# A change to a kernel

A Trainium2 kernel in raw Bass. Each change is traced through the code before it is run; then its result is given, and at the end why.

## The inputs

The reference program's inputs, by name, type and shape:

~~~text
L0_attn_x: float32 [1, 4096, 256]
L0_attn_Wq: float32 [256, 256]
L0_attn_bq: float32 [256]
L0_attn_Wk: float32 [2, 256, 256]
L0_attn_bk: float32 [2, 256]
L0_attn_Wv: float32 [2, 256, 256]
L0_attn_bv: float32 [2, 256]
L0_attn_Wo: float32 [256, 256]
L0_attn_bo: float32 [256]
L0_attn_ln_g: float32 [256]
L0_attn_ln_b: float32 [256]
L0_ffn_gate_w: float32 [256, 8]
L0_ffn_bias: float32 [8]
L0_ffn_up_w: float32 [8, 256, 1024]
L0_ffn_up_b: float32 [8, 1024]
L0_ffn_down_w: float32 [8, 1024, 256]
L0_ffn_down_b: float32 [8, 256]
L0_ffn_sw_up: float32 [256, 1024]
L0_ffn_sb_up: float32 [1024]
L0_ffn_sw_down: float32 [1024, 256]
L0_ffn_sb_down: float32 [256]
L0_c: float32 [1, 256]
L0_wmod: float32 [256, 1536]
~~~

## The kernel

This version passes the check below. Parts that the changes do not touch are left out, as marked.

~~~python
from contextlib import ExitStack
import concourse.bass as bass
from concourse import mybir
ALU = mybir.AluOpType
ACT = mybir.ActivationFunctionType
F32 = mybir.dt.float32
F32R = mybir.dt.float32r
BF16 = mybir.dt.bfloat16
U32 = mybir.dt.uint32
I32 = mybir.dt.int32
AX = mybir.AxisListType
P = 128
N, C = 4096, 256
NT = N // P
# ... lines 15 to 19 left out
E, TOPK = 8, 2
INNER = 4 * C
MK = INNER // P
TR = 2 * P
# ... lines 24 to 29 stand in the diff
SLOT = 4 * CK * INNER
EPS_LN, EPS = 1e-5, 1e-6
HALF = 512
SRAW = 229312 - 2 * CK * INNER * 4
class Map:
    def __init__(self, nc, start):
        self.nc, self.at = nc, start
# ... lines 37 to 44 left out
def adaln_block(nc, x, Wq, bq, Wk, bk, Wv, bv, Wo, bo, ln_g, ln_b, gate_w, gate_b, up_w, up_b,
# ... lines 46 to 48 left out
    sem = lambda name: ctx.enter_context(nc.semaphore(name))
    sx = nc.dram_tensor("shared_part", (N, 2 * C), F32, kind="Internal").ap()
    sx_half = sx.rearrange("n (a c) -> (n a) c", c=C)
# ... lines 52 to 55 left out
    waited = sem("waited")
    def wait(eng, semaphore, value):
        eng.wait_ge(semaphore, value)
        if not isinstance(value, int):
            eng.sem_inc(waited, 1)
# ... lines 61 to 74 left out
    keep = Map(nc, -(-nc.sbuf_base // 64) * 64)
# ... lines 76 to 78 left out
    X = keep("X", [P, NT, C], F32)
# ... lines 80 to 84 left out
    gate_fb = keep("gate_fb", [P, C], F32)
# ... lines 86 to 89 left out
    rowf = keep("rowf", [P, ETL], F32)
    nomf = keep("nomf", [P, ETL], F32)
    run = keep("run", [P, E], F32)
    expo = keep("expo", [P, 2, 128], F32)
    iota_e = keep("iota_e", [P, E], F32)
    reg_e = keep("reg_e", [P, E], F32)
    etab = keep("etab", [P, ETL], I32)
    ktab = keep("ktab", [P, ETL], I32)
# ... lines 98 to 103 stand in the diff
    su = att("su", [P, 2, CK, INNER], F32R)
    sd = att("sd", [P, 2, MK, C], F32R)
    wo_at = att.at
    wo = att("wo", [P, 2, CK, C], F32R)
# ... lines 108 to 154 left out
    b2 = Map(nc, after_q)
# ... lines 156 to 194 left out
    later = lambda g, n: not isinstance(g, int) or g >= n
# ... lines 196 to 200 left out
    with ExitStack() as mem, nc.Block() as block:
# ... lines 202 to 239 left out
        def _(pool):
            step = [0]
            def link(ins):
                step[0] += 1
                ins.then_inc(pool0, 1)
                pool.wait_ge(pool0, step[0])
# ... lines 246 to 256 left out
            for k in range(CK):
                ins = nc.gpsimd.affine_select(out=eye2[:, k], in_=eye2[:, k], compare_op=ALU.not_equal, fill=1.0,
# ... lines 259 to 319 left out
            def split(n):
                a, k, h = n // 4, n // 2 % 2, n % 2
                at = slice(h * INNER // 2, (h + 1) * INNER // 2)
                src = sraw[:, a, k, at]
# ... lines 324 to 337 left out
        def _(act):
# ... lines 339 to 342 left out
            def normal(g, t):
# ... lines 344 to 348 left out
                nc.scalar.activation(xn[:, g % XR, t, 0:C], X[:, n], ACT.Identity, bias=rs1[:, 3, n:n + 1],
                                     scale=rs1[:, 1, n:n + 1]).then_inc(xn_ok, 1)
            def high(g, k):
                act.wait_ge(tp1, 2 * g + k + 1)
                nc.scalar.copy(hT[:, g % 2, 0, k], psT[:, k]).then_inc(hi1, 1)
# ... lines 354 to 392 left out
            def scale_values():
                for i in range(KV):
                    act.wait_ge(v_eye, i + 1)
                    for k in range(CK):
                        nc.scalar.activation(wv[:, k, i * C:(i + 1) * C], wA[:, 3 + i, k], ACT.Copy,
                                             scale=s_col[:, k:k + 1]).then_inc(v_done, 1)
# ... lines 399 to 631 left out
        def _(dve):
# ... lines 633 to 665 left out
            def low(g, k):
                dve.wait_ge(hi1, 2 * g + k + 1)
                nc.vector.tensor_tensor(hT[:, g % 2, 1, k], psT[:, k], f32(hT[:, g % 2, 0, k]), ALU.subtract
                                        ).then_inc(lo1, 1)
# ... lines 670 to 686 left out
            def body(g, more):
# ... lines 688 to 697 left out
                def link(ins):
                    n[0] += 1
                    ins.then_inc(k_inv, 1)
                    dve.wait_ge(k_inv, INVERSE * g + n[0])
# ... lines 702 to 790 left out
    pf = b2("pf", [P, TG, TOPK], F32)
    post = b2("post", [P, 2, TG, TOPK], U32)
    dn = b2("dn", [P, 2, TG], F32)
# ... lines 794 to 799 stand in the diff
    upto = b2("upto", [P, E, E], F32)
    tsel = b2("tsel", [P, E, E], F32)
    tend = b2("tend", [P, E], F32)
# ... lines 803 to 806 left out
    gecm = tb("gecm", [P, ETL, E], F32)
    gej = tb("gej", [P, ETL, E], F32)
    tcmp = gej[:].rearrange("p j e -> p (j e)")[:, 0:E * NT // 2].rearrange("p (e t) -> p e t", e=E)
    tabf = b2("tabf", [P, 4, ETL], F32)
# ... lines 811 to 815 left out
    raw_up = raw("raw_up", [P, CK, INNER], F32)
    raw_dn = raw("raw_dn", [P, MK, C], F32)
    W = CK * INNER
    slot0, slot1 = Map(nc, q_at), Map(nc, phase)
    wup = [m(f"wup{i}", [P, 2, CK, INNER], F32R) for i, m in enumerate((slot0, slot1))]
    wdn = [m(f"wdn{i}", [P, 2, MK, C], F32R) for i, m in enumerate((slot0, slot1))]
    assert b2.at <= SRAW, (b2.at, SRAW)
    tb_c, tb_d, tb_pool, tab_ok, pad_st, db_in, up_in, dn_in, w_hi, w_ok = [sem(n) for n in (
        "tb_c", "tb_d", "tb_pool", "tab_ok", "pad_st", "db_in", "up_in", "dn_in", "w_hi", "w_ok")]
    bx = Map(nc, x_at)
    gx = bx("gx", [P, 2, 2, 2 * C], F32)
    fin = bx("fin", [P, 2, 2, C], F32)
    bs = bx("bs", [P, 2, C], F32)
    sm = bx("sm", [P, 2, C], F32)
    hin = bx("hin", [P, 2, 2, C], F32)
    meta = bx("meta", [P, 2, 2, META], F32)
    assert bx.at <= x_at + NT * C * 4
    h_in = [sem(f"h_in{i}") for i in range(2)]
    m_in = [sem(f"m_in{i}") for i in range(2)]
    def entry(eng, table, j, most):
        return eng.value_load(table[0:1, bass.ds(j, 1)], min_val=0, max_val=most)
    def load_rows(sp, row, u):
        sp.dma_start(hin[:, u], hs[bass.ds(row, TR), 0:C].rearrange("(h p) c -> p h c", p=P)).then_inc(h_in[u], 16)
    def load_tails(sp, row, u):
        sp.dma_start(meta[:, u], hs[bass.ds(row, TR), C:ROW].rearrange("(h p) c -> p h c", p=P)).then_inc(m_in[u], 16)
# ... lines 841 to 845 left out
    def split_hi(act, n, s, which=(0, 1)):
        for i in which:
            wait(act, (up_in, dn_in)[i], 16 * n + 16)
            src = (raw_up, raw_dn)[i][:].rearrange("p k n -> p (k n)")
            dst = (wup, wdn)[i][s][:, 0].rearrange("p k n -> p (k n)")
            for h in range(2):
                at = slice(h * W // 2, (h + 1) * W // 2)
                nc.scalar.copy(dst[:, at], src[:, at]).then_inc(w_hi, 1)
    def split_lo(dve, n, s, which=(0, 1)):
        for i in which:
            src = (raw_up, raw_dn)[i][:].rearrange("p k n -> p (k n)")
            hi, lo = [(wup, wdn)[i][s][:, a].rearrange("p k n -> p (k n)") for a in range(2)]
            for h in range(2):
                at = slice(h * W // 2, (h + 1) * W // 2)
                dve.wait_ge(w_hi, 4 * n + 2 * i + h + 1)
                ins = nc.vector.tensor_tensor(lo[:, at], src[:, at], f32(hi[:, at]), ALU.subtract)
            ins.then_inc(w_ok, 1)
# ... lines 863 to 879 left out
    with ExitStack() as mem, nc.Block() as block:
# ... lines 881 to 887 left out
        def _(pe):
            def body(g, q, att_on, ffn_on):
# ... lines 890 to 954 left out
                def rank():
                    pe.wait_ge(rt_oh, f + 1)
                    nc.tensor.matmul(psM[:, RANK:RANK + TG * E], tri[:], ohb[:].rearrange("p t e -> p (t e)"),
                                     start=True, stop=False, skip_group_check=True)
                    for t in range(TG - 1):
                        n = TG - 1 - t
                        nc.tensor.matmul(psM[:, RANK + (t + 1) * E:RANK + TG * E].rearrange("p (t e) -> p t e", e=E),
                                         one_b[:], ohb[:, t:t + 1].broadcast_to([P, n, E]), start=False,
                                         stop=(t == TG - 2), skip_group_check=True)
                    for t in range(TG):
                        mm = nc.tensor.matmul(psM[:, TOTAL:TOTAL + E], one_b[:], ohb[:, t], start=(t == 0),
                                              stop=(t == TG - 1))
                    mm.then_inc(rt_mm, 1)
                def up(m):
                    if later(f, 1) or m >= 2:
                        pe.wait_ge(u_g, MK * f + m - 1)
                    if m == 0:
                        pe.wait_ge(th_lo, 2 * f + 2)
                    n = 0
                    for k in range(CK):
                        for a, b in PASSES:
                            mm = nc.tensor.matmul(psU[:, m % 2], su[:, b, k, m * P:(m + 1) * P], h2T[:, r, a, k],
                                                  start=(n == 0), stop=(n == 5))
                            n += 1
                    mm.then_inc(u_mm, 1)
                def down(m):
                    pe.wait_ge(u_lo, MK * f + m + 1)
                    if m == 0 and later(f, 1):
                        pe.wait_ge(sh_ev, 2 * f)
                    for t in range(TG):
                        for n, (a, b) in enumerate(PASSES):
                            lhs = (ghi, glo)[a][:, m % 3, t * P:(t + 1) * P]
                            mm = nc.tensor.matmul(psY[:, t // 2, (t % 2) * C:(t % 2 + 1) * C], lhs, sd[:, b, m],
                                                  start=(m == 0 and t % 2 == 0 and n == 0),
                                                  stop=(m == MK - 1 and n == 2), skip_group_check=True)
                    mm.then_inc(d_mm, 1)
                def chunk(m):
                    if ffn_on:
                        if m < MK:
                            up(m)
                        if m >= 2:
                            down(m - 2)
# ... lines 997 to 1003 left out
                if att_on:
                    outs(1)
                chunk(1)
                if isinstance(g, int) and g == 0:
                    norms(3)
# ... lines 1009 to 1018 stand in the diff
                    turn_z(0)
                    turn_z(1)
                if ffn_on:
                    down(2)
                if att_on:
# ... lines 1024 to 1043 left out
        def _(act):
            def body(g, q, att_on, ffn_on):
                f, r = g - 1, 1 - q
                def high(mm, out, dst, k):
                    act.wait_ge(mm, 2 * g + k + 1)
                    nc.scalar.copy(dst[:, 0, k], psZ[:, k]).then_inc(out, 1)
# ... lines 1050 to 1058 left out
                def score():
                    act.wait_ge(gt_ev, f + 1)
                    nc.scalar.activation(sc[:], lg[:], ACT.Sigmoid).then_inc(gt_sc, 1)
                if not att_on:
# ... lines 1063 to 1069 stand in the diff
                    gelu(1)
                    score()
                    gelu(2)
                    gelu(3)
                if att_on:
# ... lines 1075 to 1079 left out
                if att_on and not (isinstance(g, int) and g == NG - 1):
                    g2 = g + 1
                    act.wait_ge(o_mm, 2 * g2)
                    src = qT[:, :, bass.ds(HALF * g2, HALF)]
                    nc.scalar.activation(q5[:], src, ACT.Identity, bias=expo[:, 0, 0:1]).then_inc(q_pre, 1)
# ... lines 1085 to 1094 left out
        def _(dve):
            def body(g, q, att_on, ffn_on):
# ... lines 1097 to 1106 left out
                first = isinstance(g, int) and g == 0
# ... lines 1108 to 1159 left out
                def low_g(m):
                    if ffn_on:
                        dve.wait_ge(u_hi, MK * f + m + 1)
                        nc.vector.tensor_tensor(glo[:, m % 3], gf[:, m % 2], f32(ghi[:, m % 3]), ALU.subtract
                                                ).then_inc(u_lo, 1)
                ROUTE = 20
                n = [0]
                def step(ins):
                    n[0] += 1
                    ins.then_inc(rt_dve, 1)
# ... lines 1170 to 1179 left out
                def best():
                    wait(dve, gt_sc, f + 1)
                    for t in range(TG):
                        step(nc.vector.max(mx[:, t], sc[:, t]))
# ... lines 1184 to 1194 stand in the diff
                    step(nc.vector.scalar_tensor_tensor(wt[:], mx[:, :, 0:TOPK], 0.1,
                                                        dn[:, 1].unsqueeze(2).broadcast_to([P, TG, TOPK]),
                                                        ALU.mult, ALU.mult))
                    if isinstance(f, int) and f == 0:
                        dve.wait_ge(h2_set, 1)
                    for k in range(TOPK):
                        last = nc.vector.tensor_tensor(wd[:, k], oh[:, k], wt[:, :, k:k + 1].broadcast_to([P, TG, E]),
# ... lines 1202 to 1206 left out
                def place():
# ... lines 1208 to 1212 left out
                    for k in range(TOPK):
                        nc.vector.tensor_tensor(rk2[:], rk[:], oh[:, k], ALU.mult).then_inc(pf_ok, 1)
                        dve.wait_ge(pf_ok, 2 * TOPK * f + 2 * k + 1)
                        nc.vector.tensor_reduce(pf[:, :, k], rk2[:], AX.X, ALU.add).then_inc(pf_ok, 1)
                        dve.wait_ge(pf_ok, 2 * TOPK * f + 2 * k + 2)
# ... lines 1218 to 1221 left out
                def shared_read(f):
                    dve.wait_ge(d_mm, MK * f + MK)
                    if later(f, 1):
                        dve.wait_ge(sh_st, 16 * f)
                    for h in range(2):
                        nc.vector.scalar_tensor_tensor(sh[:, 2 * h:2 * h + 2],
                                                       psY[:, h].rearrange("p (t c) -> p t c", c=C), 0.1,
                                                       sbd_row[:].unsqueeze(1).broadcast_to([P, 2, C]),
# ... lines 1230 to 1254 stand in the diff
                    gate_copy()
                out_stats(0)
                if ffn_on:
                    gate_read()
                    if later(f, 1):
# ... lines 1260 to 1292 left out
            def chain(ins):
                nn[0] += 1
                ins.then_inc(rq_ok, 1)
                dve.wait_ge(rq_ok, nn[0])
            tn = [0]
            def link(ins):
                tn[0] += 1
                ins.then_inc(tb_d, 1)
                dve.wait_ge(tb_d, tn[0])
            per_tile = lambda a: a.unsqueeze(1).broadcast_to([P, ETL, a.shape[-1]])
            def table_experts():
                dve.wait_ge(tb_c, 1)
                link(nc.vector.tensor_tensor(tcmp, run[:].unsqueeze(2).broadcast_to([P, E, NT // 2]), io_k[:], ALU.is_gt))
                link(nc.vector.tensor_reduce(ntl[:], tcmp, AX.X, ALU.add))
                link(nc.vector.tensor_tensor(tsel[:], upto[:], ntl[:].unsqueeze(1).broadcast_to([P, E, E]), ALU.mult))
                link(nc.vector.tensor_reduce(tend[:], tsel[:], AX.X, ALU.add))
                link(nc.vector.tensor_tensor(gecm[:], io_t[:].unsqueeze(2).broadcast_to([P, ETL, E]), per_tile(tend[:]),
                                             ALU.is_ge))
# ... lines 1311 to 1317 stand in the diff
                                             tend[:].unsqueeze(1).broadcast_to([P, E, E]), ALU.is_ge))
# ... lines 1319 to 1324 stand in the diff
                link(nc.vector.tensor_scalar(pari[:], ktab[:], 1, None, ALU.bitwise_and))
# ... lines 1326 to 1332 stand in the diff
                link(nc.vector.tensor_reduce(tabf[:, 2], gej[:, :, 0:E - 1], AX.X, ALU.add))
                link(nc.vector.scalar_tensor_tensor(nomf[:], io_t[:], float(TR), tabf[:, 2], ALU.mult, ALU.add))
# ... lines 1335 to 1349 stand in the diff
            pf_ok = sem("pf_ok")
            staggered(dve, body)
        @block.gpsimd
        def _(pool):
            def body(g, q, att_on, ffn_on):
# ... lines 1355 to 1364 left out
                def scatter():
# ... lines 1366 to 1368 left out
                    for t in range(TG):
                        for k in range(TOPK):
                            nc.gpsimd.indirect_dma_start(
                                out=hs[:, :], out_offset=bass.IndirectOffsetOnAxis(ap=post[:, r, t, k:k + 1], axis=0),
                                in_=h2[:, r, t], in_offset=None).then_inc(scat, 16)
# ... lines 1374 to 1384 left out
            def link(ins):
                n[0] += 1
                ins.then_inc(tb_pool, 1)
                wait(pool, tb_pool, n[0])
            link(nc.gpsimd.iota(io_t[:], [[1, ETL]], base=0, channel_multiplier=0,
# ... lines 1390 to 1395 stand in the diff
            link(nc.gpsimd.memset(prow[:], 0.0))
# ... lines 1397 to 1402 stand in the diff
            for e in range(E):
                sp.dma_start(hs[e * REG:e * REG + TR, :].rearrange("(h p) c -> p h c", p=P),
                             prow[:].unsqueeze(1).broadcast_to([P, 2, ROW])).then_inc(pad_st, 16)
            for g in range(NG):
                sp.dma_start(zero_v[:, TG * g:TG * g + TG, :], prow[:, 0:C].unsqueeze(1).broadcast_to([P, TG, C])
                             ).then_inc(zero_st, 16)
            for f in range(NG - 1):
                sp.wait_ge(sh_ev, 2 * f + 2)
                sp.dma_start(shd_v[:, bass.ds(TG * f, TG), :], sh[:]).then_inc(sh_st, 16)
                sp.wait_ge(x_ev, 2 * f + 2)
                sp.dma_start(xr_v[:, bass.ds(TG * f, TG), :], X[:, bass.ds(TG * f, TG), :]).then_inc(x_st, 16)
            sp.wait_ge(x_ev, 2 * NG)
            sp.dma_start(xr_v[:, TG * (NG - 1):NT, :], X[:, TG * (NG - 1):NT, :]).then_inc(x_st, 16)
            sp.wait_ge(tab_ok, 1)
            weights(sp, entry(sp, etab, 0, E - 1))
            sp.wait_ge(zero_st, 16 * NG)
            sp.wait_ge(x_st, 16 * NG)
            sp.wait_ge(scat, 16 * TG * TOPK * NG)
# ... lines 1421 to 1427 stand in the diff
    gu = b3("gu", [P, 2, 2, TR], F32)
    gTh = b3("gTh", [P, 2, MK, TR], F32R)
    gTl = b3("gTl", [P, 2, MK, TR], F32R)
    yc = b3("yc", [P, 2, C], F32)
    ys = b3("ys", [P, 2, 2, C], F32)
    top = b3("top", [P, 2, 2], F32)
    iota_h = b3("iota_h", [P, 2], F32)
    own = b3("own", [P, 2], F32)
    sec = b3("sec", [P, 2], F32)
    widx = b3("widx", [P, 2, 2], U32)
# ... lines 1438 to 1446 stand in the diff
    MC = MK // 2
    def tiles(eng, body, last=None):
        for j in range(4):
            body(j, j % 2, True, j // 2)
# ... lines 1451 to 1455 left out
        with ExitStack() as nest:
# ... lines 1457 to 1462 left out
            if last is not None:
                last(ET)
    def needed(eng, j):
        return eng.If_ne(eng.to_reg(entry(eng, stab, j, 2)), 2)
# ... lines 1467 to 1473 stand in the diff
        psE = mem.enter_context(nc.psum_tensor("psE", [P, 2, HALF], F32))
        @block.sync
        def _(sp):
# ... lines 1477 to 1481 left out
            def ahead(j):
                e = entry(sp, ntab, j, E - 1)
                k = entry(sp, ktab, j, E)
                with sp.If_ne(sp.to_reg(e), 0):
                    wait(sp, w_ok, 2 * k + 2)
                    weights(sp, e)
            def tails(j, u):
                row = entry(sp, rtab, j, E * REG - TR)
                if later(j, 2):
                    wait(sp, y_ok, 2 * j - 2)
                    wait(sp, s_ok, 2 * j - 2)
                load_tails(sp, row, u)
            def body(j, u, more, i):
                if isinstance(j, int) and j >= FULL:
# ... lines 1496 to 1508 stand in the diff
                pe.wait_ge(h_in[u], 16 * i + 16)
                if later(j, 1):
                    pe.wait_ge(ht_lo, j)
# ... lines 1512 to 1516 left out
            def up(j, u):
# ... lines 1518 to 1522 left out
                for s in range(2):
                    with pe.If_eq(pe.to_reg(slot), s):
                        pe.wait_ge(w_ok, 2 * k_exp + 1)
                        pe.wait_ge(ht_lo, j + 1)
                        for c in range(MC):
                            free(2 * c + 1)
                            for m in (2 * c, 2 * c + 1):
                                n = 0
                                for k in range(CK):
                                    for a, b in PASSES:
                                        mm = nc.tensor.matmul(psU[:, c, (m % 2) * TR:(m % 2 + 1) * TR],
                                                              wup[s][:, a, k, m * P:(m + 1) * P], eT[:, u, b, k],
# ... lines 1535 to 1541 stand in the diff
                    with pe.If_eq(pe.to_reg(slot), s):
                        if more:
                            turn_h(j + 2, u, i + 1)
                        pe.wait_ge(w_ok, 2 * k_exp + 2)
                        if later(j, 2):
# ... lines 1547 to 1567 stand in the diff
            def ahead(j, new, which):
                with act.If_ne(act.to_reg(new), 0):
# ... lines 1570 to 1576 stand in the diff
            def high(j, u):
                act.wait_ge(ht_mm, j + 1)
                nc.scalar.copy(eT[:, u, 0].rearrange("p k n -> p (k n)"), psH[:]).then_inc(ht_hi, 1)
            def chunk(j, u, e, c):
                wait(act, eu_mm, MC * j + c + 1)
                if later(j, 1) or c >= 2:
                    wait(act, eu_lo, MC * j + c - 1)
                for m in range(2):
                    nc.scalar.activation(gu[:, c % 2, m], psU[:, c, m * TR:(m + 1) * TR], ACT.Gelu,
                                         bias=ubias[:, bass.ds(e * MK + 2 * c + m, 1)]).then_inc(eu_g, 1)
                act.wait_ge(eu_g, MK * j + 2 * c + 2)
                if later(j, 2):
                    act.wait_ge(ey_mm, j - 1)
                nc.scalar.copy(gTh[:, u, 2 * c:2 * c + 2], gu[:, c % 2]).then_inc(eu_hi, 1)
# ... lines 1591 to 1595 left out
            def part_out(j, u, i, e):
                wait(act, ey_ev, j + 1)
                if later(j, 2):
                    wait(act, w_st[u], 32 * i)
                for h in range(2):
# ... lines 1601 to 1623 stand in the diff
        def _(dve):
            def ahead(j, new, which):
                with dve.If_ne(dve.to_reg(new), 0):
                    k = entry(dve, ktab, j, E)
                    slot = entry(dve, stab, j, 2)
                    for s in range(2):
                        with dve.If_eq(dve.to_reg(slot), 1 - s):
                            split_lo(dve, k + 1, s, which)
            def low(j, u):
                dve.wait_ge(ht_hi, j + 1)
                nc.vector.tensor_tensor(eT[:, u, 1].rearrange("p k n -> p (k n)"), psH[:],
                                        f32(eT[:, u, 0].rearrange("p k n -> p (k n)")), ALU.subtract).then_inc(ht_lo, 1)
            def low_g(j, u, c):
                dve.wait_ge(eu_hi, MC * j + c + 1)
                nc.vector.tensor_tensor(gTl[:, u, 2 * c:2 * c + 2], gu[:, c % 2],
                                        f32(gTh[:, u, 2 * c:2 * c + 2]), ALU.subtract).then_inc(eu_lo, 1)
            def targets(j, u, i):
                wait(dve, m_in[u], 16 * i + 16)
                if later(j, 2):
                    wait(dve, w_st[u], 32 * i)
                    wait(dve, o_st[u], 32 * i)
                tok, half, hi = [meta[:, u, :, n:n + 1].rearrange("p h a -> p (h a)") for n in (E + 1, E + 2, E + 3)]
                nc.vector.scalar_tensor_tensor(own[:], hi, nomf[:, bass.ds(j, 1)], hi, ALU.is_ge, ALU.mult).then_inc(ix_c, 1)
                wait(dve, ix_c, 2 * j + 1)
                nc.vector.scalar_tensor_tensor(sec[:], iota_h[:], rowf[:, bass.ds(j, 1)], own[:], ALU.add, ALU.is_equal
                                               ).then_inc(ix_c, 1)
                wait(dve, ix_c, 2 * j + 2)
                nc.vector.scalar_tensor_tensor(widx[:, u], sec[:], float(BIG), half, ALU.mult, ALU.add).then_inc(ix_ok, 1)
                nc.vector.scalar_tensor_tensor(oidx[:, u], sec[:], -float(BIG), tok, ALU.mult, ALU.add).then_inc(ix_ok, 1)
# ... lines 1653 to 1658 left out
            def total(j, u, landed, e):
# ... lines 1660 to 1665 left out
                if later(j, 1):
                    wait(dve, f_s, 2 * j)
                for h in range(2):
                    nc.vector.scalar_tensor_tensor(sm[:, h], yc[:, h], meta[:, u, h, bass.ds(e + 1, 1)], bs[:, h],
                                                   ALU.mult, ALU.add).then_inc(s_ok, 1)
            def largest(j):
                wait(dve, s_ok, 2 * j + 2)
                nc.vector.tensor_reduce(top[:, 0], sm[:], AX.X, ALU.max, apply_absolute_value=True).then_inc(f_c, 1)
                wait(dve, f_c, 3 * j + 1)
                nc.vector.tensor_scalar(top[:, 0], top[:, 0], EPS, None, ALU.add).then_inc(f_c, 1)
                wait(dve, f_c, 3 * j + 2)
                nc.vector.reciprocal(top[:, 1], top[:, 0]).then_inc(f_c, 1)
            def gated(j, u):
                wait(dve, f_c, 3 * j + 3)
                for h in range(2):
                    nc.vector.scalar_tensor_tensor(fin[:, u, h], sm[:, h], top[:, 1, h:h + 1], gate_fb[:],
                                                   ALU.mult, ALU.mult).then_inc(f_s, 1)
            def end(j, u, more):
                if more:
                    low_g(j + 1, 1 - u, 0)
                if later(j, 1):
                    largest(j - 1)
                if more:
                    low_g(j + 1, 1 - u, 1)
                if later(j, 1):
                    gated(j - 1, 1 - u)
                if more:
                    low_g(j + 1, 1 - u, 2)
            def start(j, u, i):
                e = entry(dve, etab, j - 1, E - 1)
# ... lines 1696 to 1708 stand in the diff
                        low(j + 2, u)
# ... lines 1710 to 1716 stand in the diff
                        low(j + 2, u)
                        low_g(j + 1, 1 - u, MC - 1)
                targets(j, u, i)
                ahead(j, new, (1,))
# ... lines 1721 to 1727 left out
            dve.wait_ge(io_ok, 1)
            tiles(dve, body, last)
        @block.gpsimd
        def _(pool):
            def gather(j, u, i):
# ... lines 1733 to 1762 stand in the diff
                    wait(pool, o_st[u], 32 * ((j + 1 - u) // 2))
            nc.gpsimd.iota(iota_h[:], [[P, 2]], base=0, channel_multiplier=1,
                           allow_small_or_imprecise_dtypes=True).then_inc(io_ok, 1)
# ... lines 1766 to 1789 left out
~~~

## The check

Each version is built for the chip and then run in the instruction-level simulator with its race detector on. The run must end, and the outputs must be finite and agree with the reference within bounds. A version can fail by a data race, a semaphore race, a deadlock, NaN or inf, wrong values, a read of memory that it has not written, or a refusal by the build. The simulator fills memory that was never written with NaN and refuses most reads of bytes that still belong to an earlier tile. The race detector takes semaphore waits and drains, with what follows from them, as order. Queue order serves between TensorE's matmuls and transposes, except in the row-tile case below; on another engine it does not order a compute instruction's write after an earlier compute instruction's read, whatever the distance. It also counts as data races, when nothing orders them, two engines on one PSUM bank and 32-partition quadrant, reads included; two matmuls from different row tiles of one tiling mode into one bank and quadrant; and two Pool instructions in which different Q7 cores both read or both write the same 16 partitions, the cores being counted from each operand's start partition. A wait on an engine's compute instruction covers its earlier compute instructions. Most reads of SBUF or PSUM bytes last written under another tensor's name are refused, padding included.

## Change 1, to the kernel above

~~~diff
--- before.py
+++ after.py
@@ -24,6 +24,7 @@
 REG = N + TR
 ET = N * TOPK // TR + E - 1
 ETL = ET + 1
+FULL = N * TOPK // TR
 BIG = 65536
 META = 16
 ROW = C + META
@@ -98,6 +99,7 @@
     stab = keep("stab", [P, ETL], I32)
     rtab = keep("rtab", [P, ETL], I32)
     ntab = keep("ntab", [P, ETL], I32)
+    vtab = keep("vtab", [P, ETL - FULL], I32)
     ubias = keep("ubias", [P, E * MK], F32)
     phase = keep.at
     att = Map(nc, phase)
@@ -794,6 +796,7 @@
     wt = b2("wt", [P, TG, TOPK], F32)
     wd = b2("wd", [P, 2, TG, E], F32)
     io_t = b2("io_t", [P, ETL], F32)
+    io_v = b2("io_v", [P, ETL - FULL], F32)
     io_k = b2("io_k", [P, E, NT // 2], F32)
     ntl = b2("ntl", [P, E], F32)
     used = b2("used", [P, E], F32)
@@ -1009,10 +1012,13 @@
                 if isinstance(g, int) and g == 1:
                     pe.wait_ge(gt_ev, 1)
                     norms(7)
-                chunk(2)
+                if att_on:
+                    chunk(2)
+                else:
+                    up(2)
+                    rank()
+                    down(0)
                 chunk(3)
-                if not att_on:
-                    rank()
                 if ffn_on:
                     up(4)
                 if att_on:
@@ -1063,7 +1069,7 @@
                     score()
                     for m in range(MK):
                         gelu(m)
-                    split_hi(act, 0, 0)
+                    split_hi(act, 0, 0, (0,))
                     return
                 if ffn_on:
                     gelu(0)
@@ -1184,11 +1190,15 @@
                     for t in range(TG):
                         step(nc.vector.max_index(ix[:, t], mx[:, t], sc[:, t]))
                 def choose():
+                    choose_two()
+                    choose_rest()
+                def choose_two():
                     step(nc.vector.tensor_copy(ixf[:], ix[:, :, 0:TOPK]))
                     for k in range(TOPK):
                         step(nc.vector.tensor_tensor(oh[:, k], iota_e[:].unsqueeze(1).broadcast_to([P, TG, E]),
                                                      ixf[:, :, k:k + 1].broadcast_to([P, TG, E]), ALU.is_equal))
                     nc.vector.tensor_tensor(ohb[:], oh[:, 0], oh[:, 1], ALU.add).then_inc(rt_oh, 1)
+                def choose_rest():
                     step(nc.vector.tensor_tensor(dn[:, 0], mx[:, :, 0], mx[:, :, 1], ALU.add))
                     step(nc.vector.tensor_scalar(dn[:, 0], dn[:, 0], EPS, None, ALU.add))
                     step(nc.vector.reciprocal(dn[:, 1], dn[:, 0]))
@@ -1230,25 +1240,28 @@
                                                        ALU.mult, ALU.add).then_inc(sh_ev, 1)
                 if not att_on:
                     gate_copy()
+                    shared_read(f - 1)
                     gate_read()
-                    shared_read(f - 1)
                     best()
+                    choose_two()
                     low_g(0)
+                    choose_rest()
+                    place()
                     low_g(1)
-                    choose()
                     low_g(2)
-                    place()
-                    low_g(3)
                     dve.wait_ge(rt_dve, ROUTE * NG)
                     table_experts()
+                    low_g(3)
+                    table_spans()
                     low_g(4)
+                    table_rows()
                     low_g(5)
+                    table_used()
+                    low_g(6)
                     table_slots()
-                    low_g(6)
                     low_g(7)
-                    table_rows()
+                    table_next()
                     shared_read(f)
-                    split_lo(dve, 0, 0, (0,))
                     return
                 out_read(0)
                 if ffn_on:
@@ -1311,7 +1324,7 @@
                 last = gecm[:, :, 0:E - 1]
                 link(nc.vector.tensor_reduce(tabf[:, 0], last, AX.X, ALU.add))
                 nc.vector.tensor_copy(etab[:], tabf[:, 0]).then_inc(tab_ok, 1)
-            def table_slots():
+            def table_used():
                 link(nc.vector.tensor_scalar(used[:], run[:], 0.0, None, ALU.is_gt))
                 link(nc.vector.tensor_tensor(tbeg[:], tend[:], ntl[:], ALU.subtract))
                 link(nc.vector.tensor_tensor(tsel[:], tend[:].unsqueeze(2).broadcast_to([P, E, E]),
@@ -1319,6 +1332,7 @@
                 link(nc.vector.tensor_reduce(nxt[:], tsel[:], AX.X, ALU.add))
                 link(nc.vector.scalar_tensor_tensor(nxt[:], nxt[:], float(E), nxt[:], ALU.is_lt, ALU.mult))
                 link(nc.vector.tensor_tensor(nxt[:], nxt[:], used[:], ALU.mult))
+            def table_slots():
                 link(nc.vector.tensor_tensor(gej[:], gecm[:], per_tile(used[:]), ALU.mult))
                 link(nc.vector.tensor_reduce(tabf[:, 1], gej[:], AX.X, ALU.add))
                 link(nc.vector.tensor_copy(ktab[:], tabf[:, 1]))
@@ -1326,7 +1340,7 @@
                 link(nc.vector.tensor_copy(tabf[:, 3], pari[:]))
                 link(nc.vector.scalar_tensor_tensor(tabf[:, 3], gecm[:, :, E - 1], 2.0, tabf[:, 3], ALU.mult, ALU.max))
                 nc.vector.tensor_copy(stab[:], tabf[:, 3])
-            def table_rows():
+            def table_spans():
                 last = gecm[:, :, 0:E - 1]
                 link(nc.vector.tensor_scalar(jump[:], ntl[:], -float(TR), float(REG), ALU.mult, ALU.add))
                 link(nc.vector.tensor_tensor(gej[:, :, 0:E - 1], last, per_tile(jump[:, 0:E - 1]), ALU.mult))
@@ -1335,15 +1349,21 @@
                 link(nc.vector.tensor_scalar(cap[:], run[:], -float(TR), 0.0, ALU.add, ALU.max))
                 link(nc.vector.tensor_tensor(cap[:], cap[:], reg_e[:], ALU.add))
                 link(nc.vector.tensor_tensor(dcap[:, 0:E - 1], cap[:, 1:E], cap[:, 0:E - 1], ALU.subtract))
+            def table_rows():
+                last = gecm[:, :, 0:E - 1]
                 link(nc.vector.tensor_tensor(gej[:, :, 0:E - 1], last, per_tile(dcap[:, 0:E - 1]), ALU.mult))
                 link(nc.vector.tensor_reduce(tabf[:, 1], gej[:, :, 0:E - 1], AX.X, ALU.add))
                 link(nc.vector.scalar_tensor_tensor(tabf[:, 1], tabf[:, 1], cap[:, 0:1], nomf[:], ALU.add, ALU.min))
                 link(nc.vector.tensor_scalar(tabf[:, 3], gecm[:, :, E - 1], -1.0, 1.0, ALU.mult, ALU.add))
                 link(nc.vector.tensor_tensor(tabf[:, 2], tabf[:, 1], tabf[:, 3], ALU.mult))
-                nc.vector.tensor_copy(rtab[:], tabf[:, 2])
-                nc.vector.tensor_copy(rowf[:], tabf[:, 2])
+                link(nc.vector.tensor_copy(rowf[:], tabf[:, 2]))
+                nc.vector.tensor_copy(rtab[:], tabf[:, 2]).then_inc(tab_ok, 1)
+            def table_next():
                 link(nc.vector.tensor_tensor(gej[:], io_t[:].unsqueeze(2).broadcast_to([P, ETL, E]), per_tile(tbeg[:]),
                                              ALU.is_equal))
+                link(nc.vector.tensor_reduce(tabf[:, 1, FULL:ETL], gej[:, FULL:ETL], AX.X, ALU.add))
+                link(nc.vector.tensor_scalar(tabf[:, 1, FULL:ETL], tabf[:, 1, FULL:ETL], 1.0, 32.0, ALU.min, ALU.mult))
+                nc.vector.tensor_tensor(vtab[:], tabf[:, 1, FULL:ETL], io_v[:], ALU.add)
                 link(nc.vector.tensor_tensor(gej[:], gej[:], per_tile(nxt[:]), ALU.mult))
                 link(nc.vector.tensor_reduce(tabf[:, 0], gej[:], AX.X, ALU.add))
                 nc.vector.tensor_copy(ntab[:], tabf[:, 0]).then_inc(tab_ok, 1)
@@ -1390,6 +1410,8 @@
                                 allow_small_or_imprecise_dtypes=True))
             link(nc.gpsimd.iota(io_k[:], [[0, E], [TR, NT // 2]], base=0, channel_multiplier=0,
                                 allow_small_or_imprecise_dtypes=True))
+            for j in range(FULL, ETL):
+                link(nc.gpsimd.memset(io_v[:, j - FULL:j - FULL + 1], float(32 * ((j - 1) // 2))))
             link(nc.gpsimd.memset(upto[:], 1.0))
             link(nc.gpsimd.affine_select(out=upto[:], in_=upto[:], compare_op=ALU.is_ge, fill=0.0, base=0,
                                          pattern=[[1, E], [-1, E]], channel_multiplier=0))
@@ -1397,6 +1419,12 @@
             link(nc.gpsimd.memset(prow[:, C + E + 1:C + E + 3], float(BIG)))
             nc.gpsimd.memset(prow[:, C + E + 3:C + E + 4], 2.0 * BIG).then_inc(tb_c, 1)
             staggered(pool, body)
+            for h in range(2):
+                at = slice(h * W // 2, (h + 1) * W // 2)
+                src, hi, lo = [a.rearrange("p k n -> p (k n)")[:, at] for a in (raw_up[:], wup[0][:, 0], wup[0][:, 1])]
+                pool.wait_ge(w_hi, h + 1)
+                ins = nc.gpsimd.tensor_tensor(lo, src, f32(hi), ALU.subtract)
+            ins.then_inc(w_ok, 1)
         @block.sync
         def _(sp):
             sp.wait_ge(tb_c, 1)
@@ -1421,7 +1449,6 @@
             sp.wait_ge(tab_ok, 2)
             load_rows(sp, entry(sp, rtab, 0, E * REG - TR), 0)
             load_rows(sp, entry(sp, rtab, 1, E * REG - TR), 1)
-            load_tails(sp, entry(sp, rtab, 0, E * REG - TR), 0)
     b3 = Map(nc, after_q)
     dbias = b3("dbias", [P, E, C], F32)
     eT = b3("eT", [P, 2, 2, CK, TR], F32R)
@@ -1438,9 +1465,10 @@
     oidx = b3("oidx", [P, 2, 2], U32)
     assert b3.at <= SRAW, (b3.at, SRAW)
     names = ("ht_mm", "ht_hi", "ht_lo", "eu_mm", "eu_g", "eu_hi", "eu_lo",
-             "ey_mm", "ey_ev", "y_ok", "s_ok", "b_ok", "ix_c", "ix_ok", "io_ok", "f_c", "f_s")
+             "ey_mm", "ey_ev", "y_ok", "s_ok", "b_ok", "ix_c", "ix_ok", "io_ok", "f_c", "f_s",
+             "e_half", "t_ev")
     (ht_mm, ht_hi, ht_lo, eu_mm, eu_g, eu_hi, eu_lo, ey_mm, ey_ev, y_ok, s_ok, b_ok, ix_c, ix_ok, io_ok, f_c, f_s,
-     ) = [sem(n) for n in names]
+     e_half, t_ev) = [sem(n) for n in names]
     g_in = [sem(f"g_in{i}") for i in range(2)]
     w_st = [sem(f"w_st{i}") for i in range(2)]
     o_st = [sem(f"o_st{i}") for i in range(2)]
@@ -1467,7 +1495,6 @@
     def unneeded(eng, j):
         return eng.If_eq(eng.to_reg(entry(eng, stab, j, 2)), 2)
     assert ET % 2 == 1
-    FULL = N * TOPK // TR
     with ExitStack() as mem, nc.Block() as block:
         psU = mem.enter_context(nc.psum_tensor("psUp", [P, MC, HALF], F32))
         psH = mem.enter_context(nc.psum_tensor("psH", [P, HALF], F32))
@@ -1496,13 +1523,17 @@
                     tails(j, u)
                 if more:
                     rows(j + 2, u)
+                if more:
+                    ahead(j + 1)
                 if not isinstance(j, int) or j + 1 < FULL:
                     tails(j + 1, 1 - u)
-                if more:
-                    ahead(j + 1)
+            def last(j):
+                for u in range(2):
+                    sp.wait_ge(h_in[u], 16 * ((min(j + 1, ET) + 2 - u) // 2))
+            load_tails(sp, entry(sp, rtab, 0, E * REG - TR), 0)
             sp.dma_start(dbias[:], down_b.partition_broadcast(P)).then_inc(db_in, 16)
             ahead(0)
-            tiles(sp, body)
+            tiles(sp, body, last)
         @block.tensor
         def _(pe):
             def turn_h(j, u, i):
@@ -1535,7 +1566,7 @@
                                                               start=(n == 0), stop=(n == 5))
                                         n += 1
                             mm.then_inc(eu_mm, 1)
-            def down(j, u, more, i):
+            def down(j, u, more, i, final=False):
                 slot = entry(pe, stab, j, 2)
                 k_exp = entry(pe, ktab, j, E)
                 for s in range(2):
@@ -1547,21 +1578,35 @@
                             pe.wait_ge(ey_ev, j - 1)
                         pe.wait_ge(eu_lo, MC * j + MC)
                         for h in range(2):
+                            bank = u
+                            if final and h:
+                                pe.wait_ge(ey_ev, j)
+                                bank = 1 - u
                             n = 0
                             for m in range(MK):
                                 for a, b in PASSES:
-                                    mm = nc.tensor.matmul(psE[:, u, h * C:(h + 1) * C],
+                                    mm = nc.tensor.matmul(psE[:, bank, h * C:(h + 1) * C],
                                                           (gTh, gTl)[a][:, u, m, h * P:(h + 1) * P], wdn[s][:, b, m],
                                                           start=(n == 0), stop=(n == 3 * MK - 1))
                                     n += 1
+                            if final and not h:
+                                mm.then_inc(e_half, 1)
                         mm.then_inc(ey_mm, 1)
             turn_h(0, 0, 0)
             up(0, 0)
             turn_h(1, 1, 0)
             def body(j, u, more, i):
-                if more:
+                if not more:
+                    down(j, u, False, i, True)
+                elif isinstance(j, int) and j + 1 >= FULL:
+                    with unneeded(pe, j + 1):
+                        down(j, u, False, i, True)
+                    with needed(pe, j + 1):
+                        up(j + 1, 1 - u)
+                        down(j, u, True, i)
+                else:
                     up(j + 1, 1 - u)
-                down(j, u, more, i)
+                    down(j, u, True, i)
             tiles(pe, body)
         @block.scalar
         def _(act):
@@ -1570,7 +1615,10 @@
                     k = entry(act, ktab, j, E)
                     slot = entry(act, stab, j, 2)
                     if later(j, 1):
-                        wait(act, ey_mm, j)
+                        if 0 in which:
+                            wait(act, eu_mm, MC * j)
+                        else:
+                            wait(act, ey_mm, j)
                     for s in range(2):
                         with act.If_eq(act.to_reg(slot), 1 - s):
                             split_hi(act, k + 1, s, which)
@@ -1601,23 +1649,28 @@
                     nc.scalar.activation(ys[:, u, h], yc[:, h], ACT.Copy, scale=meta[:, u, h, bass.ds(e + 1, 1)]
                                          ).then_inc(y_ok, 1)
             def last(j):
-                part_out(j - 1, 1 - j % 2, (j - 1) // 2, entry(act, etab, j - 1, E - 1))
+                f, u = j - 1, 1 - j % 2
+                e = entry(act, etab, f, E - 1)
+                wait(act, w_st[u], 32 * (f // 2))
+                for h in range(2):
+                    act.wait_ge(t_ev, h + 1)
+                    nc.scalar.activation(ys[:, u, h], yc[:, h], ACT.Copy, scale=meta[:, u, h, bass.ds(e + 1, 1)]
+                                         ).then_inc(y_ok, 1)
             def body(j, u, more, i):
                 new = entry(act, ntab, j, E - 1)
                 if more:
                     e1 = entry(act, etab, j + 1, E - 1)
+                ahead(j, new, (0,))
                 if later(j, 1):
                     part_out(j - 1, 1 - u, i - 1 + u, entry(act, etab, j - 1, E - 1))
-                ahead(j, new, (0,))
                 if more and isinstance(j, int) and j + 1 >= FULL:
                     with needed(act, j + 1):
                         chunks(j + 1, 1 - u, e1)
-                    with unneeded(act, j + 1):
-                        high(j + 2, u)
                 elif more:
                     chunks(j + 1, 1 - u, e1)
                 ahead(j, new, (1,))
             high(0, 0)
+            split_hi(act, 0, 0, (1,))
             chunks(0, 0, entry(act, etab, 0, E - 1))
             tiles(act, body, last)
         @block.vector
@@ -1696,13 +1749,39 @@
                 result(j - 1, 1 - u, e)
                 total(j - 1, 1 - u, 32 * i + 32 * u, e)
             def last(j):
-                start(j, j % 2, j // 2)
-                end(j, j % 2, False)
+                f, u = j - 1, 1 - j % 2
+                e = entry(dve, etab, f, E - 1)
+                wait(dve, g_in[u], 32 * (f // 2) + 32)
+                wait(dve, s_ok, 2 * f)
+                wait(dve, f_s, 2 * f)
+                wait(dve, y_ok, 2 * f)
+                nc.vector.tensor_tensor(bs[:], gx[:, u, :, C:2 * C], gx[:, u, :, 0:C], ALU.add).then_inc(b_ok, 1)
+                for h in range(2):
+                    if h:
+                        dve.wait_ge(ey_mm, f + 1)
+                    else:
+                        dve.wait_ge(e_half, 1)
+                    nc.vector.tensor_tensor(yc[:, h:h + 1], psE[:, 1 - u if h else u, h * C:(h + 1) * C].unsqueeze(1),
+                                            dbias[:, bass.ds(e, 1), :], ALU.add).then_inc(t_ev, 1)
+                    dve.wait_ge(t_ev, h + 1)
+                    dve.wait_ge(b_ok, f + 1)
+                    nc.vector.scalar_tensor_tensor(sm[:, h], yc[:, h], meta[:, u, h, bass.ds(e + 1, 1)], bs[:, h],
+                                                   ALU.mult, ALU.add).then_inc(s_ok, 1)
+                    dve.wait_ge(s_ok, 2 * f + h + 1)
+                    nc.vector.tensor_reduce(top[:, 0, h:h + 1], sm[:, h:h + 1], AX.X, ALU.max, apply_absolute_value=True
+                                            ).then_inc(f_c, 1)
+                    dve.wait_ge(f_c, 3 * f + 3 * h + 1)
+                    nc.vector.tensor_scalar(top[:, 0, h:h + 1], top[:, 0, h:h + 1], EPS, None, ALU.add).then_inc(f_c, 1)
+                    dve.wait_ge(f_c, 3 * f + 3 * h + 2)
+                    nc.vector.reciprocal(top[:, 1, h:h + 1], top[:, 0, h:h + 1]).then_inc(f_c, 1)
+                    dve.wait_ge(f_c, 3 * f + 3 * h + 3)
+                    nc.vector.scalar_tensor_tensor(fin[:, u, h], sm[:, h], top[:, 1, h:h + 1], gate_fb[:],
+                                                   ALU.mult, ALU.mult).then_inc(f_s, 1)
             def body(j, u, more, i):
                 new = entry(dve, ntab, j, E - 1)
+                ahead(j, new, (0,))
                 if later(j, 1):
                     start(j, u, i)
-                ahead(j, new, (0,))
                 if more and isinstance(j, int) and j + 1 >= FULL:
                     with needed(dve, j + 1):
                         end(j, u, True)
@@ -1710,7 +1789,6 @@
                         low_g(j + 1, 1 - u, MC - 1)
                     with unneeded(dve, j + 1):
                         end(j, u, False)
-                        low(j + 2, u)
                 else:
                     end(j, u, more)
                     if more:
@@ -1733,30 +1811,52 @@
                 wait(pool, m_in[u], 16 * i + 16)
                 if later(j, 2):
                     wait(pool, s_ok, 2 * j - 2)
-                if later(j, 1):
+                if isinstance(j, int) and j >= FULL:
+                    wait(pool, w_st[u], 32 * i)
+                    landed = pool.value_load(vtab[0:1, j - FULL:j - FULL + 1], min_val=32, max_val=16 * ETL)
+                    wait(pool, w_st[1 - u], landed)
+                elif later(j, 1):
                     wait(pool, w_st[1 - u], 32 * i + 32 * u)
                 for h in range(2):
                     token = bass.IndirectOffsetOnAxis(ap=meta[:, u, h, 0:1].bitcast(U32), axis=0)
                     nc.gpsimd.indirect_dma_start(out=gx[:, u, h], out_offset=None, in_=sx[:, :], in_offset=token
                                                  ).then_inc(g_in[u], 16)
+            def part(j, u, h):
+                first = bass.IndirectOffsetOnAxis(ap=widx[:, u, h:h + 1], axis=0)
+                nc.gpsimd.indirect_dma_start(out=sx_half[:, :], out_offset=first, in_=ys[:, u, h], in_offset=None,
+                                             bounds_check=2 * N - 1, oob_is_err=False).then_inc(w_st[u], 16)
+            def finished(j, u, h):
+                token = bass.IndirectOffsetOnAxis(ap=oidx[:, u, h:h + 1], axis=0)
+                nc.gpsimd.indirect_dma_start(out=out[0], out_offset=token, in_=fin[:, u, h], in_offset=None,
+                                             bounds_check=N - 1, oob_is_err=False, compute_op=ALU.add).then_inc(o_st[u], 16)
             def body(j, u, more, i):
-                wait(pool, ix_ok, 2 * j + 2)
-                wait(pool, y_ok, 2 * j + 2)
-                wait(pool, g_in[u], 32 * i + 32)
-                for h in range(2):
-                    first = bass.IndirectOffsetOnAxis(ap=widx[:, u, h:h + 1], axis=0)
-                    nc.gpsimd.indirect_dma_start(out=sx_half[:, :], out_offset=first, in_=ys[:, u, h], in_offset=None,
-                                                 bounds_check=2 * N - 1, oob_is_err=False).then_inc(w_st[u], 16)
-                if not isinstance(j, int) or j + 1 < FULL:
+                def whole():
+                    wait(pool, ix_ok, 2 * j + 2)
+                    wait(pool, y_ok, 2 * j + 2)
+                    wait(pool, g_in[u], 32 * i + 32)
+                    for h in range(2):
+                        part(j, u, h)
                     gather(j + 1, 1 - u, i + u)
-                elif more:
+                    wait(pool, f_s, 2 * j + 2)
+                    for h in range(2):
+                        finished(j, u, h)
+                def halves():
+                    wait(pool, ix_ok, 2 * j + 2)
+                    wait(pool, g_in[u], 32 * i + 32)
+                    for h in range(2):
+                        wait(pool, y_ok, 2 * j + h + 1)
+                        part(j, u, h)
+                        wait(pool, f_s, 2 * j + h + 1)
+                        finished(j, u, h)
+                if not more:
+                    halves()
+                elif isinstance(j, int) and j + 1 >= FULL:
+                    with unneeded(pool, j + 1):
+                        halves()
                     with needed(pool, j + 1):
-                        gather(j + 1, 1 - u, i + u)
-                wait(pool, f_s, 2 * j + 2)
-                for h in range(2):
-                    token = bass.IndirectOffsetOnAxis(ap=oidx[:, u, h:h + 1], axis=0)
-                    nc.gpsimd.indirect_dma_start(out=out[0], out_offset=token, in_=fin[:, u, h], in_offset=None,
-                                                 bounds_check=N - 1, oob_is_err=False, compute_op=ALU.add).then_inc(o_st[u], 16)
+                        whole()
+                else:
+                    whole()
             def last(j):
                 for u in range(2):
                     wait(pool, w_st[u], 32 * ((j + 1 - u) // 2))
~~~

### Trace

1. Hunks in order.
- `FULL = N * TOPK // TR` = 32 moves to the top; ET = 39, ETL = 40. `vtab` [P,8] I32 is added in `keep`, `io_v` [P,8] F32 in `b2`.
- PE, last routing pass: `rank()` now sits between `up(2)` and `down(0)`.
- ACT splits only the up weights there. `choose` becomes two functions; the DVE order of the last pass changes and its `split_lo` goes.
- Table functions are re-cut; `tab_ok` gains an increment at `rtab`; `vtab` is written in `table_next`.
- Pool fills `io_v`, and after `staggered` subtracts the up-weight lows.
- SP moves the first `load_tails`, puts `ahead(j + 1)` before `tails`, and gains `last`.
- New semaphores `e_half`, `t_ev`; the final tile runs in halves on PE, DVE, ACT and Pool.
- `ahead(j, new, (0,))` goes earlier on ACT and DVE, with the wait on `eu_mm`.
- Pool `gather` waits on a loaded `landed`.

2. Does `rank()` before `down(0)` close a cycle? `rank` needs `rt_oh` f+1, from `choose_two`, which needs `best`, `gt_sc` and ACT's `score()`. `score()` precedes the gelus and needs `gt_ev` from `gate_read`. DVE now does `shared_read(f - 1)` before `gate_read`; it waits for `d_mm` = MK*f, the downs of the previous f, queued earlier on PE. `up(2)` needs `u_g` MK*f+1, the first gelu. `low_g(0)` follows `choose_two`, and `down(0)` follows `rank`. `place` waits for `rank`, which no later low gates. `down(0)`'s `sh_ev` 2f now comes early. No cycle in the printed lines; lines 1208-1212 are left out.

3. Tables. `gej` is written in turn by spans, rows, slots and next, each with `link`, which waits on completion. `jump`, `cap` and `dcap` depend on `ntl`, `run` and `reg_e`, ready after `table_experts`. `tabf[:, 2]` is read by the unlinked `rtab` copy; nothing later writes it. `tabf[:, 3]` in slots overwrites a value whose reader was linked. The unlinked `stab` copy is followed only by linked work on other buffers. `tbeg`, `used`, `nxt` come before `table_next`. The `vtab` add reads `tabf[:, 1]` after links, and nothing rewrites it. `tab_ok`: etab 1, rtab 2, ntab 3; SP's wait for 2 guards exactly the `rtab` it reads. The other tables are read in the next Block.

4. `io_v` is filled by linked Pool memsets ahead of the memset that raises `tb_c`, on which `table_experts` waits, so it is defined before the read. The new buffers hold 32 bytes a partition each; the totals cannot be formed.

5. Pool's subtraction. `wait_ge(w_hi, h + 1)` matches ACT's two halves, and ACT's wait on `up_in` covers `raw_up`. All operands are SBUF fp32 or F32R, legal on Pool. `w_ok` becomes 1 on the second half, covering the first. Could `wup[0][:, 1]` at `q_at` lie on live table buffers? `b2` starts at `after_q`; `tb` is created in left-out lines 803-806, so that placement cannot be closed. The down halves: ACT does `split_hi(act, 0, 0, (1,))` after `high(0, 0)`, giving `w_hi` 3 and 4. DVE's matching low lies in left-out 1721-1727 or nearby; the old code also needed it in this block, since its earlier call had only `(0,)`.

6. `ahead(j, (0,))` with `eu_mm` >= MC*j: tile j starts an expert, so the other slot held expert k-1, last read by `up(j-1)`, whose MC increments finish at MC*j. DVE's low waits on `w_hi`, so it follows too. Raw reuse: SP waits `w_ok` 2k+2, both pieces of index k. For a one-tile expert SP's `ahead(j + 1)` needs DVE's `ahead(j,(1,))`; that comes after `targets(j)`, whose tails were loaded in SP's body j-1, and does not need `tails(j+1)`. No deadlock.

7. Final tile f, u = f%2. PE writes h=0 to bank u, raises `e_half`, waits `ey_ev` f (tile f-1 read out of bank 1-u), then writes h=1 to bank 1-u. DVE reads bank u for h=0 meanwhile: different banks, no conflict. `ey_mm` f+1 guards h=1. `f_c` runs 3f+1 to 3f+6; earlier `largest` calls left 3f. `s_ok` 2f+h+1 matches DVE's own wait; `f_s` 2f+1 and 2f+2, `t_ev` 1 and 2 match Pool and ACT. Old readers of `yc`, `bs`, `sm`, `top` are covered by `y_ok`, `s_ok`, `f_s`; `fin` by the `o_st` wait in `targets`. Shapes: `top[:, 0, h:h+1]` is [P,1] from [P,1,C]; the `yc` operands are all [P,1,C].

8. SP `last`: for a stop after j tiles, rows 0..j+1 were loaded. For j = 36: 0..37, 19 per slot; the formula gives 39//2 = 19 and 38//2 = 19. For j = 39: rows 0..39, 20 each; 41//2 = 20, 40//2 = 20. The removed `high`/`low` in the unneeded branch go with PE's `turn_h`, which the final `down` also skips.

9. `gather(j)` for j >= 32. `landed` is 32*((j-1)//2), plus 32 if tile j begins an expert. For j = 33: 512 or 544; tile 32's two parts bring w_st[0] to 544. j = 38: 576 or 608, within 32..640. Thus a non-starting tile no longer waits for the parts of j-1. Are those needed? Tile j-1 has the same expert, and a token has distinct experts, so distinct tokens need nothing from it.

10. But `rowf` = min(`cap`, `nomf`) clamps an expert's last tile, so it overlaps tile j-1. Then `gather(j)` reads the `sx` rows of overlapped tokens while `part(j-1)` may still write them, and `part(j)` rewrites non-owned rows. For expert 7 every record should be its token's higher one: an owned row has `sec` = 1, `widx` past 2N-1, and tile j-1 writes nothing. The collision then needs a last, non-starting tile of a lower expert at index 32 or above. With about 36 tiles, and four or five for expert 7, expert 6 ends near 30 or 31. A sparse expert 7 would expose a race, though the data read is discarded. The routing counts are not printed, so this stays possible only.

11. Pool `halves`: `part(j, u, h)` waits both gathers by `g_in`, and `y_ok` 2j+h+1; `finished` waits `f_s` 2j+h+1, and `widx`/`oidx` by `ix_ok`. Counts agree.

12. No certain fault appears. The riskiest new access is `gather(j)` against `part(j-1)`; for the highest expert it is closed by `float(BIG), half` with the bounds check, and at expert starts by the added 32. Next is Pool's early write at `q_at`. The forecast is a pass, a data race being the main alternative.

Verdict before the run: it passes the check (chance of passing: 66 in 100).

### Result

The version passed the check. It also gave the right result on a Trainium2 chip.

## Why change 1 passed

A near version failed with a semaphore race:

~~~text
SemaphoreRace: The program ends on core 0 but no engine of the core is ordered after these semaphore increments. Wait for each on core 0 before the program ends (a plain Pool drain also waits for Pool's own DMAs):
  semaphore $189 h_in1: SP (I-6833) (incremented it to 288)
~~~

From that version to this one:

~~~diff
--- before.py
+++ after.py
@@ -1528,8 +1528,11 @@
                 if not isinstance(j, int) or j + 1 < FULL:
                     tails(j + 1, 1 - u)
+            def last(j):
+                for u in range(2):
+                    sp.wait_ge(h_in[u], 16 * ((min(j + 1, ET) + 2 - u) // 2))
             load_tails(sp, entry(sp, rtab, 0, E * REG - TR), 0)
             sp.dma_start(dbias[:], down_b.partition_broadcast(P)).then_inc(db_in, 16)
             ahead(0)
-            tiles(sp, body)
+            tiles(sp, body, last)
         @block.tensor
         def _(pe):
~~~

The easiest place to break was the early stop. The changed PE code calls `down(j, u, False, i, True)` when the next tile is unneeded, so `turn_h(j + 2, u, i + 1)` and its wait `pe.wait_ge(h_in[u], 16 * i + 16)` no longer run. The `high(j + 2, u)` and `low(j + 2, u)` that consumed that turn go with it. Yet `if more:` still lets SP issue `rows(j + 2, u)` in that trip, so one load has no reader to wait for it.

The near version shows this. Its message names `h_in1`, raised to 288 with nothing ordered after it. 288 is 18 loads of 16, rows 1, 3, ..., 35. The unread row is two past the final tile, so the final tile was likely 33, a stop after 34 tiles.

In the passing version `last` on SP waits on both slots: `16 * ((min(j + 1, ET) + 2 - u) // 2)`. With j = 34 that gives 37 // 2 = 18 and 36 // 2 = 18, so 288 on each; rows 0 to 35 are 18 per slot. The earlier kernel was protected by the `turn_h` wait in `down(j, u, more, i)`, which PE ran with `more` true whether or not the next tile was needed.

The deciding rule comes from the message: every DMA's semaphore increment needs an engine ordered after it before the program ends.

The trace in hindsight. Step 8 decided it: it counted the rows loaded against SP's `last` and tied the removed `high`/`low` to the skipped `turn_h`. It did not say that this skipped turn held the only wait on the extra load. Two details are false. Step 3 says that only linked work follows the `stab` copy, yet `low_g(7)`, the `vtab` add, the `ntab` copy and `shared_read(f)` are not linked; none of them writes `stab` or `tabf[:, 3]`. Step 6 says that the tails of tile j are loaded in SP's body j-1, which holds only below `FULL`; from there on body j loads them itself, still ahead of `ahead(j + 1)`. Step 2 left lines 1208-1212 unseen, and step 5 left the placement of the `tb` buffers and DVE's first down-weight subtraction open; the pass settles those for this input. Step 10's "about 36 tiles" was a guess; the near run points to 34. Its possible overlap of `gather` with a preceding `part` did not show in this run, and no run with another routing is shown.

To carry over. When a change skips a consumer on an early-exit path, check whether the loads issued ahead for that consumer still run, and that something waits for their last increment on every exit count.
